# A change to a kernel

A Trainium2 kernel in raw Bass. Each change is traced through the code before it is run; then its result is given, and at the end why.

## The inputs

From the reference program:

~~~python
kernel_name = 'mk_early_fusion_d1_tok_img256_r4_17954a'
~~~

The reference program's inputs, by name, type and shape:

~~~text
x: float32 [16, 3, 224, 224]
txt: float32 [16, 512, 64]
L0_tok_W: float32 [64, 768]
L0_tok_b: float32 [64]
L0_attn_W_qkv: float32 [64, 192]
L0_attn_b_qkv: float32 [192]
L0_attn_W_out: float32 [64, 64]
L0_attn_b_out: float32 [64]
L0_ffn_hl_w: float32 [4, 16, 64]
L0_ffn_hl_b: float32 [4, 16]
L0_ffn_wq: float32 [4, 4, 16, 16]
L0_ffn_wk: float32 [4, 16, 16]
L0_ffn_wv: float32 [4, 16, 16]
L0_ffn_gate_w: float32 [4, 4, 64]
L0_ffn_gate_b: float32 [4, 4]
L0_ffn_ln_g: float32 [16]
L0_ffn_ln_b: float32 [16]
L0_ffn_fc1_w: float32 [16, 16]
L0_ffn_fc1_b: float32 [16]
L0_ffn_fc2_w: float32 [16, 16]
L0_ffn_fc2_b: float32 [16]
L0_ffn_fnorm_g: float32 [16]
L0_ffn_fnorm_b: float32 [16]
L0_ffn_fgate_w: float32 [4, 64]
~~~

## The kernel

This version passes the check below. Parts that the changes do not touch are left out, as marked.

~~~python
import numpy as np
from contextlib import ExitStack
import concourse.bass as bass
from concourse import mybir
from concourse.alu_op_type import AluOpType as ALU
ACT = mybir.ActivationFunctionType
AX = mybir.AxisListType
F32 = mybir.dt.float32
BF16 = mybir.dt.bfloat16
U8 = mybir.dt.uint8
P = 128
BATCH, CHANNELS, IMAGE, PATCH = 16, 3, 224, 16
GRID = IMAGE // PATCH
PATCHES = GRID * GRID
TEXT = 512
E = 64
SEQ = PATCHES + TEXT
TILES = -(-SEQ // P)
TAIL = SEQ - (TILES - 1) * P
PADDED = TILES * P
HEADS, EXPERTS, D = 4, 4, 16
PAIR = 2
PAIRS = BATCH // PAIR
KCHUNKS = CHANNELS * PATCH * PATCH // P
IMG_TAIL = PATCHES - P
TXT_HEAD = P - IMG_TAIL
BANK = 512
LN_EPS = 1e-5
DIV_EPS = 1e-7
NORM_EPS = 1e-12
INNER_EPS = 1e-8
MASKED = -1e30
RAWC = EXPERTS * (D + 1)
SELC = RAWC + EXPERTS * EXPERTS
def columns(parts):
    at, n = {}, 0
    for name, w in parts:
        at[name] = (n, n + w)
        n += w
    return at, n
# ... lines 41 to 45 left out
def packed(columns_of, total, parts):
    w = np.zeros((P, total), np.float32)
    for name, row, block in parts:
        lo, hi = columns_of[name]
        block = np.asarray(block)
        w[row:row + block.shape[0], lo:hi] = block.reshape(block.shape[0], hi - lo)
    return w
def layouts(inputs):
# ... lines 54 to 88 left out
    each = lambda name: rep(np.tile(w[name], HEADS))
    b1 = np.zeros((1, 2 * E), np.float32)
    b1[0, 0:E] = np.tile(w["L0_ffn_fc1_b"], HEADS)
    w3 = packed(W3, W3_COLS, (
        ("sel", 0, sel.reshape(P, HEADS * SELC)), ("f1", 0, f1.reshape(E, 2 * E)), ("f1", E, b1),
        ("f2", 0, f2.reshape(E, E)), ("f2", E, np.tile(w["L0_ffn_fc2_b"], HEADS)[None, :]),
# ... lines 95 to 98 left out
UNITS_S = []
# ... lines 100 to 104 left out
UNITS_M = []
# ... lines 106 to 112 left out
UNITS = len(UNITS_S)
assert UNITS == len(UNITS_M) == 22
SLOTS = HEADS * UNITS
PIECES = ((12, 0, 0, BANK),
# ... lines 117 to 125 left out
LAST_UNIT = [max(u for u, x in enumerate(UNITS_S) if x[0] == j) for j in range(TILES)]
Q_PARTS, K_PARTS = (1, 1, 2, 2, 1, 3), (1, 2, 1, 2, 3, 1)
PARTS = len(Q_PARTS)
KDIM = PARTS * D
MROWS = 3
MASK_LAG, OT_AT, SEL_AT = 1, 27, 35
MAX_STEPS = (
    "max_whole", "max1", "max_rest", "max2", "max3"
)
NORM_STEPS = (
    "a_sum", "a_mean", "a_centred", "a_var", "a_norm"
)
FF_STEPS = (
    "den_rec", "gate_logits", "gate_biased", "gate_max", "gate_sub", "gate_sum", "gate_den", "gate_rec",
    "mix_w", "mixture", "y_in", "y_sum", "y_mean", "y_centred", "y_var", "y_norm", "y_gain", "y_out",
    "fx_mask", "fc2", "z_in", "z_sum", "z_mean", "z_centred", "z_var", "z_norm", "z_gain", "z_out",
    "fg_logits", "fg_max", "fg_sub", "fg_sum", "fg_rec", "fgate"
)
STEPS = {step: (group, steps) for group, steps in (("max_steps", MAX_STEPS), ("norm_steps", NORM_STEPS), ("ff_steps", FF_STEPS))
         for step in steps}
def query_tile(i):
    return (0, TAIL) if i == 0 else (TAIL + (i - 1) * P, P)
def rows(tile):
    return P if tile < TILES - 1 else TAIL
def build(nc, a, out):
    ctx = ExitStack()
    with ctx:
        signals = {}
        def S(name):
            if name not in signals:
                signals[name] = ctx.enter_context(nc.semaphore(name))
            return signals[name]
        def sb(name, shape, dt=F32, stack=ctx):
            return stack.enter_context(nc.sbuf_tensor(name, shape, dt))
        H = sb("H", [P, BATCH, TILES, E])
        IDENT = sb("IDENT", [P, P])[:, :]
        IDB = sb("IDB", [P, P], BF16)
        MASKB = sb("MASKB", [P, P], BF16)
        W3S = sb("W3S", [P, W3_COLS])
        part3 = lambda name: W3S[:, W3[name][0]:W3[name][1]]
        HLT = part3("hlt")[0:E + 1, :]
        WQ = sb("WQ", [P, 2, P])
        WK = sb("WK", [P, 2 * E])
        HLD = WK[0:E + 1, E:2 * E]
        WV = sb("WV", [P, HEADS, 32])
        F1, F2, FGW = part3("f1"), part3("f2"), part3("fgw")
        SEL = part3("sel").rearrange("p (n c) -> p n c", n=HEADS)
        R = sb("R", [P, HEADS, TILES, D])
        GB = part3("gb").rearrange("p (n e) -> p n e", n=HEADS)
        LNG, LNB, FNG, FNB = (part3(name).rearrange("p (n d) -> p n d", n=HEADS) for name in ("lng", "lnb", "fng", "fnb"))
        NEG_HALF = sb("NEG_HALF", [P, HEADS * TILES])[:, :]
        PS = ctx.enter_context(nc.psum_tensor("PS", [P, 8, BANK], F32))
        first = ExitStack()
        W1S = sb("W1S", [P, W1_COLS], stack=first)
        WT, TOKB = W1S[:, 0:KCHUNKS * E].rearrange("p (c e) -> p c e", c=KCHUNKS), W1S[:, W1["tokb"][0]:W1["tokb"][1]]
        W2S = sb("W2S", [P, W2_COLS], stack=first)
        part2 = lambda name: W2S[:, W2[name][0]:W2[name][1]]
        X = sb("X", [P, 2, PAIR, KCHUNKS, PATCHES], stack=first)
        TOKT = sb("TOKT", [P, PATCHES], stack=first)
        WKBD = sb("WKBD", [P, P], stack=first)
        WQBD = sb("WQBD", [P, P], stack=first)
        VOBD = sb("VOBD", [P, P], stack=first)
        VOW = sb("VOW", [P, E], stack=first)
        BVW = sb("BVW", [P, E], stack=first)
        BVO = sb("BVO", [P, E], stack=first)
        BKQ = sb("BKQ", [P, 2], stack=first)
        CM = sb("CM", [P, 2], stack=first)
        XC = sb("XC", [P, PAIR * TILES, E], stack=first)
        SQ = sb("SQ", [P, PAIR * TILES, E], stack=first)
        XN = sb("XN", [P, 2, TILES, P], stack=first)
        XNT = sb("XNT", [P, PADDED], stack=first)
# ... lines 197 to 200 left out
        KKS = sb("KKS", [P, 1], stack=first)
        KKD = sb("KKD", [P, P], stack=first)
        GTB = sb("GTB", [P, P], stack=first)
        KV1 = sb("KV1", [P, E], stack=first)
        KVW = sb("KVW", [P, P + 2], stack=first)
        TMP = sb("TMP", [P, TILES, PAIR, E], stack=first)
        ST = sb("ST", [P, 9, TILES * PAIR], stack=first)
        (SUM, VAR, STD, RSTD, K2SE, RK, NQ, QLEN, FQ) = (ST[:, n, :] for n in range(9))
        EPS = sb("EPS", [P, 1], stack=first)
        SN = sb("SN", [P, 4], stack=first)
        first.close()
        PT = [sb(f"PT{j}", [P, EXPERTS, SEQ - j * P]) for j in range(TILES)]
        OT = sb("OT", [P, PADDED])
        RAW = sb("RAW", [P, HEADS, TILES, SELC])
        GL = sb("GL", [P, HEADS * TILES, EXPERTS, EXPERTS])
        MIXP = sb("MIXP", [P, HEADS * TILES, D, EXPERTS])
        Y = sb("Y", [P, HEADS * TILES, D])
        YC = sb("YC", [P, HEADS * TILES, D])
        FX = sb("FX", [P, TILES, HEADS, D])
        FM = sb("FM", [P, TILES, HEADS, D], BF16)
        FO = sb("FO", [P, TILES, HEADS, D])
        OUT = sb("OUT", [P, TILES, E])
        FXT = sb("FXT", [P, PADDED])
        FMT = sb("FMT", [E, PADDED], BF16)
        HXT = sb("HXT", [P, PADDED])
        S4 = sb("S4", [P, 6, HEADS * TILES, EXPERTS])
        QA = [sb(f"QA{p}", [P, HEADS * EXPERTS, SEQ], BF16) for p in range(2)]
        KA = [sb(f"KA{p}", [P, HEADS, SEQ], BF16) for p in range(2)]
        MT = [sb(f"MT{p}", [P, HEADS, SEQ], U8) for p in range(2)]
        VA = [sb(f"VA{p}", [P, TILES, HEADS, 32]) for p in range(2)]
        XFT = [sb(f"XFT{p}", [P, PADDED]) for p in range(2)]
# ... lines 232 to 234 left out
        QR = sb("QR", [P, SEQ])
# ... lines 236 to 238 left out
        MK = sb("MK", [P, SEQ], U8)
        NM = sb("NM", [P, TILES, HEADS * EXPERTS])
        NP = sb("NP", [P, 2, HEADS * EXPERTS])
        NR = sb("NR", [P, TILES, 8])
        NB = sb("NB", [P, 2, TILES, 3, 8], BF16)
        NT = [sb(f"NT{h}", [24, SEQ], BF16) for h in range(2)]
        AC = sb("AC", [P, TILES, E])
        AS = sb("AS", [P, TILES, E])
        AN = sb("AN", [P, TILES, E])
        FOT = FXT[0:E, :]
        RD, LG, EG, W4 = (S4[:, n, :, :] for n in range(4))
        FL, FE = (S4[:, n, 0:TILES, :] for n in (4, 5))
        S1 = sb("S1", [P, 20, HEADS * TILES])
        def it_static(it):
            return it if isinstance(it, int) else None
        def schedule(eng, iteration, its=range(-1, BATCH + 1), slots=None):
            def run(it, p):
                t = it_static(it)
                known = t is not None
                iteration(it, p,
                          C=not known or 0 <= t < BATCH,
                          M=not known or 0 <= t + 1 < BATCH,
                          A=not known or 0 <= t + 2 < BATCH,
                          D1=not known or 0 <= t - 1 < BATCH,
                          prev_a=not known or 0 <= t + 1 < BATCH,
                          first=known and t < 1, **({} if slots is None else {"slots": slots}))
            for it in its:
                run(it, it % 2)
        EARLY = {(3, 1): (0, 5), (4, 1): (5, 9), (5, 1): (9, 14), (6, 0): (14, 19), (6, 1): (19, 21),
                 (7, 0): (21, 27), (7, 1): (27, 42), (8, 0): (42, 65), (8, 1): (65, SLOTS)}
        def early(eng, iteration, step, half):
            if (step, half) in EARLY:
                schedule(eng, iteration, (-2,), range(*EARLY[step, half]))
        def apart(eng):
            eng.sem_inc(S("apart"), 1)
        def done(eng, step, times):
            group, steps = STEPS[step]
            eng.wait_ge(S(group), (times - 1) * len(steps) + steps.index(step) + 1)
        def at_least(eng, name, value):
            if isinstance(value, int) and value <= 0:
                return
            if name in STEPS:
                done(eng, name, value)
            else:
                eng.wait_ge(S(name), value)
        def halves(width):
            return ((0, width // 2), (width // 2, width))
        S_BANKS, M_BANKS, PV_BANK, MISC = (0, 1), (2, 3, 4), 5, 7
        def ring_bank(banks, p, slot):
            return banks[(slot + (p if SLOTS % len(banks) else 0)) % len(banks)]
        def bank_left(banks, it, p, slot):
            ring = len(banks)
            if slot >= ring:
                return it * SLOTS + slot - ring + 1
            last = max(x for x in range(SLOTS) if ring_bank(banks, 1 - p, x) == ring_bank(banks, p, slot))
            return (it - 1) * SLOTS + last + 1
        def first_out(it):
            return isinstance(it, int) and it == 1
        PROJ_HALF = (2, 0, 1)
        OUT_LAG, NORM_LAG = 0, 8
        PROJ_AT = (22, 27, 39, 42, 65, 73)
        V_AT, TURN_AT, RESID_AT = (3, 5), (18, 20), 21
        DEN_AT, MIX_AT, Y_AT = 16, 31, 33
        FX_AT, FC1_AT, FC2_AT, Z_AT = (49, 50), (51, 54), 60, 63
        FO_AT, FG_AT = (76, 78), 82
        MAX0_AT, MAX1_AT = 56, 11
        CLEARS, WIDE_CLEARS = 13, 3
        def known_first_heads(b):
            return isinstance(b, int) and b < HEADS
        TB = TILES * PAIR
        def pair(i):
            return H[:, i * PAIR:(i + 1) * PAIR, :, :].rearrange("p b t e -> p t b e")
        def pair_rows(i):
            return H[:, i * PAIR:(i + 1) * PAIR, :, :].rearrange("p b t e -> p (b t) e")
        def two_banks(bank, width=PADDED):
            return PS[:, bank:bank + 2, :].rearrange("p a n -> p (a n)")[:, 0:width]
        def per_token(x, width=E):
            return x.rearrange("p (t b o) -> p t b o", b=PAIR, o=1).broadcast_to((P, TILES, PAIR, width))
        def per_batch(x):
            return x.rearrange("p (b t o) -> p b t o", b=PAIR, o=1).broadcast_to((P, PAIR, TILES, E))
        def t2_part(lo, hi):
            return PS[:, 4:6, 0:TILES // 2 * (P + 2)].rearrange("p a (t n) -> p a t n", n=P + 2)[:, :, :, lo:hi]
        KK_AT, GT_AT, KVW_AT, Q4S_AT, T2_END = 0, 160, 320, 256, TILES // 2 * (P + 2)
        STEPS_FROM = -2
        block = ctx.enter_context(nc.Block())
        @block.sync
        def _(sp):
            sp.dma_start(W1S[:, :], a["w1"]).then_inc(S("w1_in"), 16)
            def patches(i):
                if i >= 2:
                    sp.wait_ge(S("tok_psum"), i - 1)
                sp.dma_start(X[:, i % 2, :, :, :], a["x"][i, :, :, :, :]).then_inc(S(f"x_in{i}"), 16)
            def txt(i):
                b = slice(i * PAIR, (i + 1) * PAIR)
                sp.dma_start(H[:, b, 2:TILES, :], a["txt"][:, b, 2:TILES, :]).then_inc(S(f"txt_in{i}"), 16)
                sp.dma_start(H[IMG_TAIL:P, b, 1, :], a["txt"][IMG_TAIL:P, b, 1, :]).then_inc(S(f"txt_in{i}"), 16)
# ... lines 335 to 341 left out
            def parts_in(b, p, half, first):
                h8, n2 = half * 8, half * 2
                sp.wait_ge(S("q3"), 6 * b + 2 * half + 4)
                if not first:
                    sp.wait_ge(S("scores"), (b - 2) * SLOTS + (half + 1) * SLOTS // 2)
                for r, (x, y) in enumerate(zip(Q_PARTS, K_PARTS)):
                    sp.dma_start(QA[p][r * D:(r + 1) * D, h8:h8 + 8, :], (Q1, Q2, Q3)[x - 1][:, half, :]
                                 ).then_inc(S(f"q_in{half}"), 16)
                for r, (x, y) in enumerate(zip(Q_PARTS, K_PARTS)):
                    sp.dma_start(KA[p][r * D:(r + 1) * D, n2:n2 + 2, :], (K1, K2B, K3)[y - 1][half * 32:half * 32 + 32, :]
                                 ).then_inc(S(f"k_in{half}"), 16)
            def max_in(b, p, half):
                sp.wait_ge(S("max_sbuf"), 2 * b + half + 1)
                sp.dma_start(QA[p][P - MROWS:P, half * 8:half * 8 + 8, :], NT[half][:, :]).then_inc(S(f"max_in{half}"), 16)
            def iteration(it, p, C, M, A, D1, prev_a, first):
                if prev_a:
                    parts_in(it + 1, 1 - p, 1, first)
                if C:
                    max_in(it, p, 1)
                if prev_a:
                    sp.wait_ge(S("cleared"), 7)
                    sp.wait_ge(S("pads"), 2 * (it + 1) + 2)
                    if not first:
                        sp.wait_ge(S("ot"), HEADS * it)
                    for e in range(EXPERTS):
                        sp.dma_start(MT[1 - p][32 * e:32 * e + D, :, :], MK[E:2 * E, :]).then_inc(S("pads_in"), 16)
                if A:
                    parts_in(it + 2, p, 0, it_static(it) in (-2, -1))
                if M:
                    max_in(it + 1, 1 - p, 0)
                if D1:
                    sp.wait_ge(S("out_made"), it)
                    b = it - 1
                    o = out[bass.ds(b, 1), :, :] if not isinstance(b, int) else out[b:b + 1, :, :]
                    sp.dma_start(o[:, 0:SEQ - TAIL, :].rearrange("o (t p) e -> p (o t) e", p=P), OUT[:, 0:TILES - 1, :]
                                 ).then_inc(S("out_dma"), 16)
                    sp.dma_start(o[:, SEQ - TAIL:SEQ, :].rearrange("o p e -> (o p) e"), OUT[0:TAIL, TILES - 1, :]
                                 ).then_inc(S("out_dma"), 16)
# ... lines 380 to 382 left out
        def _(pool):
# ... lines 384 to 387 left out
            def clear(first, end):
                for n in range(first, end):
                    pool.memset(*clears[n]).then_inc(S("cleared"), 1)
                    pool.wait_ge(S("cleared"), n + 1)
            def iteration(it, p, C, M, A, D1, prev_a, first, slots=range(SLOTS)):
                def mask(b, n, j):
                    r = rows(j)
                    units = [u for u, x in enumerate(UNITS_S) if x[0] == j and x[1] == j * P]
                    pool.wait_ge(S("exped"), b * SLOTS + n * UNITS + max(units) + 1)
                    apart(pool)
                    pool.affine_select(out=PT[j][0:r, :, 0:r], in_=PT[j][0:r, :, 0:r], pattern=[[0, EXPERTS], [1, r]],
                                       compare_op=ALU.is_ge, fill=0.0, base=0, channel_multiplier=-1
                                       ).then_inc(S("masked"), 1)
                for slot in slots:
                    if A:
                        b = it + 2
                        if slot == 8:
                            done(pool, "a_var", b + 1)
# ... lines 406 to 411 left out
                        if slot == 9 and it_static(it) == -1:
                            pool.wait_ge(S("a_rstd"), 2)
                            clear(CLEARS - 5, CLEARS)
                        for idx, at in enumerate(PROJ_AT):
                            if slot == at + OUT_LAG + 3:
                                half, c = PROJ_HALF[idx // 2], idx % 2
                                lo, hi = halves(SEQ)[c]
# ... lines 419 to 423 left out
                                apart(pool)
                                pool.tensor_scalar(mid, src, 1.0, 0.0, ALU.mult, ALU.add).then_inc(S("q2"), 1)
                                pool.wait_ge(S("q2"), 6 * b + idx + 1)
                                pool.tensor_tensor(low, src, mid, ALU.subtract).then_inc(S("q3"), 1)
                                if half == 2:
                                    pool.wait_ge(S("q3"), 6 * b + idx + 1)
                    if D1:
                        b = it - 1
                        if slot == DEN_AT + 1:
                            pool.wait_ge(S("raw"), HEADS * (b + 1))
                            done(pool, "den_rec", b + 1)
                            pool.tensor_tensor(GL[:, :, :, :].rearrange("p k g e -> p k e g"), RAW[:, :, :, RAWC:SELC].rearrange("p n t (e g) -> p (n t) e g", e=EXPERTS),
                                               RD.rearrange("p k (e o) -> p k e o", o=1).broadcast_to((P, HEADS * TILES, EXPERTS, EXPERTS)),
                                               ALU.mult).then_inc(S("gate_parts"), 1)
                        for n in range(HEADS):
                            if slot == DEN_AT + 9 + n:
                                done(pool, "mix_w", b + 1)
                                k6 = slice(n * TILES, (n + 1) * TILES)
                                pool.tensor_tensor(MIXP[:, k6, :, :].rearrange("p k d e -> p k e d"),
                                                   RAW[:, n, :, 0:RAWC].rearrange("p t (e c) -> p t e c", e=EXPERTS)[:, :, :, 0:D],
                                                   W4[:, k6, :].rearrange("p k (e o) -> p k e o", o=1).broadcast_to((P, TILES, EXPERTS, D)),
                                                   ALU.mult).then_inc(S("mixed"), 1)
                        for name, at, v in (("y", Y_AT + 4, 6), ("z", Z_AT + 4, 12)):
                            if slot == at:
                                done(pool, f"{name}_var", b + 1)
                                apart(pool)
                                pool.tensor_scalar(S1[:, v, :], S1[:, v - 1, :], 1.0 / D, INNER_EPS, ALU.mult, ALU.add
                                                   ).then_inc(S(f"{name}_eps"), 1)
                                pool.wait_ge(S(f"{name}_eps"), b + 1)
                                pool.tensor_tensor(S1[:, v + 1, :], S1[:, v, :], NEG_HALF, ALU.pow).then_inc(S(f"{name}_rstd"), 1)
                        if slot == SLOTS - 1:
                            done(pool, "fgate", b + 1)
                            if not first_out(it):
                                pool.wait_ge(S("out_dma"), 32 * b)
                            pool.tensor_tensor(OUT[:, :, :].rearrange("p t (n d) -> p (t n) d", n=HEADS),
                                               FO[:, :, :, :].rearrange("p t n d -> p (t n) d"),
                                               FE.rearrange("p t (n o) -> p (t n) o", o=1).broadcast_to((P, HEADS * TILES, D)),
                                               ALU.mult).then_inc(S("out_gated"), 1)
                            pool.wait_ge(S("out_gated"), b + 1)
                            pool.tensor_tensor(OUT[:, :, :], OUT[:, :, :], H[:, bass.ds(b, 1), :, :].rearrange("p o t e -> p (o t) e"),
                                               ALU.add).then_inc(S("out_made"), 1)
                    for n in range(-1, HEADS):
                        for j in range(TILES):
# ... lines 467 to 478 left out
            for step in range(STEPS_FROM, PAIRS + 1):
                nx, back = step + 1, step - 1
                if 0 <= nx < PAIRS:
                    pool.wait_ge(S("rstd"), nx + 1)
                    at_least(pool, "gt_psum", nx - 1)
                    pool.tensor_tensor(XN[:, nx % 2, :, :].rearrange("p t (b e) -> p b t e", b=PAIR),
                                       XC[:, :, :].rearrange("p (b t) e -> p b t e", b=PAIR), per_batch(RSTD),
                                       ALU.mult).then_inc(S("xn"), 1)
                    pool.wait_ge(S("w_bvo"), 1)
                    pool.tensor_tensor(pair(nx), pair(nx),
# ... lines 489 to 499 left out
        def _(act):
            def iteration(it, p, C, M, A, D1, prev_a, first, slots=range(SLOTS)):
                def exponentials(slot):
                    n, u = divmod(slot, UNITS)
                    j, lo, w, e0, ne = UNITS_S[u]
                    count = it * SLOTS + slot
                    r = rows(j)
                    act.wait_ge(S("scores"), count + 1)
                    if UNITS_S[u - 1][0] != j or u == 0:
                        at_least(act, "summed", (it * HEADS + n - 1) * TILES + j + 1)
                    act.activation(PT[j][0:r, e0:e0 + ne, lo - j * P:lo - j * P + w],
                                   PS[0:r, ring_bank(S_BANKS, p, slot), 0:ne * w].rearrange("p (e w) -> p e w", e=ne),
                                   ACT.Exp).then_inc(S("exped"), 1)
                def raw(b, n):
                    act.wait_ge(S("raw_psum"), b * HEADS + n + 1)
                    if n == 0:
                        at_least(act, "mixed", HEADS * b)
                    act.copy(RAW[:, n, :, :], PS[:, 7, 0:TILES * SELC].rearrange("p (t c) -> p t c", t=TILES)).then_inc(S("raw"), 1)
                def maxima(b, half):
                    act.wait_ge(S("max_psum"), 2 * b + half + 1)
                    at_least(act, f"max_in{half}", 16 * b)
                    act.copy(NT[half][:, :], PS[0:24, 7, 0:SEQ // 2].bitcast(BF16)).then_inc(S("max_sbuf"), 1)
                for slot in slots:
# ... lines 523 to 533 left out
                    if A:
# ... lines 535 to 543 left out
                        if slot == RESID_AT + OUT_LAG and known_first_heads(b):
                            act.wait_ge(S("resid_psum"), b + 1)
                            act.copy(R[:, b, :, :], PS[:, MISC, 0:TILES * D].rearrange("p (t d) -> p t d", t=TILES)).then_inc(S("resid"), 1)
                        for idx, at in enumerate(PROJ_AT):
                            if slot == at + OUT_LAG:
# ... lines 549 to 552 left out
                                if half == 0:
                                    act.wait_ge(S("pads"), 2 * b + c + 1)
                                act.copy(QR[:, lo:hi], PS[:, MISC, 0:hi - lo]).then_inc(S("q_out"), 1)
                            if slot == at + OUT_LAG + 1:
                                half, c = PROJ_HALF[idx // 2], idx % 2
# ... lines 558 to 563 left out
                                dst, src = (Q1[:, half, lo:hi], QR[:, lo:hi]) if half < 2 else (K1[:, lo:hi], QR[0:E, lo:hi])
                                act.wait_ge(S("q_out"), 6 * b + idx + 1)
                                act.copy(dst, src).then_inc(S("q1"), 1)
                    if M:
                        for c, at in enumerate(V_AT):
# ... lines 569 to 575 left out
                    if D1:
                        b = it - 1
                        if slot == DEN_AT + 5:
                            done(act, "gate_sub", b + 1)
                            act.activation(EG, LG, ACT.Exp).then_inc(S("gate_exp"), 1)
                        for name, at in (("y", Y_AT + 2), ("z", Z_AT + 2)):
                            if slot == at:
                                done(act, f"{name}_centred", b + 1)
                                act.activation(GL[:, :, :, :].rearrange("p k e g -> p k (e g)"), YC[:, :, :], ACT.Square
                                               ).then_inc(S(f"{name}_squared"), 1)
                        for c, at in enumerate(FX_AT):
                            if slot == at + OUT_LAG:
                                lo, hi = halves(PADDED)[c]
                                act.wait_ge(S("fxt_psum"), 2 * b + c + 1)
                                act.copy(FXT[0:E, lo:hi], PS[0:E, 7, 0:hi - lo]).then_inc(S("fxt"), 1)
                        for c, at in enumerate(FO_AT):
                            if slot == at + OUT_LAG:
# ... lines 593 to 599 left out
            act.dma_start(W2S[:, :], a["w2"]).then_inc(S("w2_in"), 16)
            act.dma_start(W3S[:, :], a["w3"]).then_inc(S("w3_in"), 16)
            for step in range(STEPS_FROM, PAIRS + 1):
                tk, nx, mid, back = step + 2, step + 1, step, step - 1
                MID, BACK = 0 <= mid < PAIRS, 0 <= back
# ... lines 605 to 612 left out
                if 0 <= nx < PAIRS:
                    act.wait_ge(S("centred"), nx + 1)
                    at_least(act, "var", nx)
                    act.activation(SQ[:, :, :], XC[:, :, :], ACT.Square).then_inc(S("squared"), 1)
                if BACK:
                    act.wait_ge(S("gt_psum"), back + 1)
# ... lines 619 to 665 left out
        def _(dve):
            def stage(ins, name):
                ins.then_inc(S(STEPS[name][0] if name in STEPS else name), 1)
            def iteration(it, p, C, M, A, D1, prev_a, first, slots=range(SLOTS)):
                def maximum(b, slot):
                    n, u = divmod(slot, UNITS)
                    i, lo, w, e0, ne = UNITS_M[u]
                    r = query_tile(i)[1]
                    heads = slice(n * EXPERTS + e0, n * EXPERTS + e0 + ne)
                    dst = NM[0:r, i, heads] if lo == 0 else NP[0:r, i - (TILES - 2), heads]
                    dve.wait_ge(S("max_scores"), b * SLOTS + slot + 1)
                    dve.tensor_reduce(dst, PS[0:r, ring_bank(M_BANKS, 1 - p, slot), 0:ne * w].rearrange("p (e w) -> p e w", e=ne), AX.X, ALU.max,
                                      negate=True).then_inc(S("maxed"), 1)
# ... lines 679 to 697 left out
                def sums(b, n, q):
                    dve.wait_ge(S("summed"), (b * HEADS + n + 1) * TILES)
                    dve.wait_ge(S("pads_in"), 16 * EXPERTS * (b + 1))
                    at_least(dve, "raw_psum", b * HEADS + n)
                    stage(dve.tensor_tensor(OT[:, 0:SEQ], PS[:, PV_BANK:PV_BANK + 2, :].rearrange("p a w -> p (a w)")[:, 0:SEQ],
                                            MT[q][:, n, :], ALU.mult), "ot")
                def inner_norm(name, b, slot, at, src, v, gain, bias, dst):
                    k24 = HEADS * TILES
                    s1 = lambda x: S1[:, x, :].rearrange("p (k o) -> p k o", o=1).broadcast_to((P, k24, D))
                    if slot == at:
                        done(dve, f"{name}_in", b + 1)
                        stage(dve.reduce_sum(S1[:, v - 3, :], src, AX.X), f"{name}_sum")
                    if slot == at:
                        done(dve, f"{name}_sum", b + 1)
                        stage(dve.tensor_scalar(S1[:, v - 2, :], S1[:, v - 3, :], 1.0 / D, None, ALU.mult), f"{name}_mean")
                    if slot == at + 1:
                        done(dve, f"{name}_mean", b + 1)
                        stage(dve.tensor_tensor(YC[:, :, :], src, s1(v - 2), ALU.subtract), f"{name}_centred")
                    if slot == at + 3:
                        dve.wait_ge(S(f"{name}_squared"), b + 1)
                        stage(dve.reduce_sum(S1[:, v - 1, :], GL[:, :, :, :].rearrange("p k e g -> p k (e g)"), AX.X), f"{name}_var")
                    if slot == at + NORM_LAG:
                        dve.wait_ge(S(f"{name}_rstd"), b + 1)
                        stage(dve.tensor_tensor(YC[:, :, :], YC[:, :, :], s1(v + 1), ALU.mult), f"{name}_norm")
                    if slot == at + NORM_LAG + 1:
                        done(dve, f"{name}_norm", b + 1)
                        stage(dve.tensor_tensor(YC[:, :, :], YC[:, :, :], gain[:, 0:1, :].broadcast_to((P, k24, D)), ALU.mult), f"{name}_gain")
                    if slot == at + NORM_LAG + 2:
                        done(dve, f"{name}_gain", b + 1)
                        stage(dve.tensor_tensor(dst, YC[:, :, :] if name == "z" else YC[:, :, :].rearrange("p (n t) d -> p n t d", n=HEADS),
                                                bias[:, 0:1, :].broadcast_to((P, k24, D)) if name == "z" else
                                                bias[:, 0:1, :].rearrange("p o (t d) -> p o t d", t=1).broadcast_to((P, HEADS, TILES, D)),
                                                ALU.add), f"{name}_out")
                for slot in slots:
# ... lines 732 to 744 left out
                    if A:
# ... lines 746 to 749 left out
                            if it_static(it) == -2:
                                dve.wait_ge(S("h2_done"), 1)
                            stage(dve.reduce_sum(S1[:, 0, 0:TILES], h, AX.X), "a_sum")
                        if slot == 2:
                            done(dve, "a_sum", b + 1)
                            stage(dve.tensor_scalar(S1[:, 16, 0:TILES], S1[:, 0, 0:TILES], 1.0 / E, None, ALU.mult), "a_mean")
                        if slot == 3:
                            done(dve, "a_mean", b + 1)
                            stage(dve.tensor_tensor(AC[:, :, :], h, s1(16), ALU.subtract), "a_centred")
                        if slot == 6:
                            dve.wait_ge(S("a_squared"), b + 1)
                            stage(dve.reduce_sum(S1[:, 1, 0:TILES], AS[:, :, :], AX.X), "a_var")
                        if slot == 9:
                            dve.wait_ge(S("a_rstd"), b + 1)
                            stage(dve.tensor_tensor(AN[:, :, :], AC[:, :, :], s1(3), ALU.mult), "a_norm")
# ... lines 765 to 769 left out
                                top = Q1[:, half, lo:hi] if half < 2 else K1[:, lo:hi]
                                dve.wait_ge(S("q1"), 6 * b + idx + 1)
                                stage(dve.tensor_tensor(QR[0:r, lo:hi], QR[0:r, lo:hi], top, ALU.subtract), "q_rest")
                        for c, at in enumerate(PROJ_AT[:2]):
                            if slot == at + OUT_LAG + 3:
                                lo, hi = halves(SEQ)[c]
                                at_least(dve, "pads_in", 16 * EXPERTS * b)
                                stage(dve.tensor_scalar(MK[E:2 * E, lo:hi], QR[E:2 * E, lo:hi], 0.0, None, ALU.not_equal), "pads")
                    if D1:
                        b = it - 1
                        k24 = HEADS * TILES
# ... lines 781 to 783 left out
                            stage(dve.reciprocal(RD, RAW[:, :, :, 0:RAWC].rearrange("p n t (e c) -> p (n t) e c", e=EXPERTS)[:, :, :, D]), "den_rec")
                        if slot == DEN_AT + 3:
                            dve.wait_ge(S("gate_parts"), b + 1)
                            stage(dve.reduce_sum(LG, GL[:, :, :, :], AX.X), "gate_logits")
                        if slot == DEN_AT + 3:
                            done(dve, "gate_logits", b + 1)
                            stage(dve.tensor_tensor(LG.rearrange("p (n t) g -> p n t g", n=HEADS), LG.rearrange("p (n t) g -> p n t g", n=HEADS),
                                                    GB[:, :, :].rearrange("p n (t g) -> p n t g", t=1).broadcast_to((P, HEADS, TILES, EXPERTS)),
                                                    ALU.add), "gate_biased")
                        if slot == DEN_AT + 4:
                            done(dve, "gate_biased", b + 1)
                            stage(dve.reduce_max(S1[:, 17, :], LG, AX.X), "gate_max")
                        if slot == DEN_AT + 4:
                            done(dve, "gate_max", b + 1)
                            stage(dve.tensor_tensor(LG, LG, bc4(17), ALU.subtract), "gate_sub")
# ... lines 799 to 802 left out
                            stage(dve.tensor_tensor(W4, EG, RD, ALU.mult), "gate_den")
# ... lines 804 to 809 left out
                            stage(dve.tensor_tensor(W4, W4, bc4(19), ALU.mult), "mix_w")
# ... lines 811 to 815 left out
                            dve.wait_ge(S("resid"), HEADS)
                            stage(dve.tensor_tensor(Y[:, :, :], Y[:, :, :], R[:, :, :, :].rearrange("p n t d -> p (n t) d"), ALU.add), "y_in")
                        inner_norm("y", b, slot, Y_AT, Y[:, :, :], 6, LNG, LNB, FX[:, :, :, :].rearrange("p t n d -> p n t d"))
                        if slot == Y_AT + NORM_LAG + 3:
                            done(dve, "y_out", b + 1)
                            stage(dve.tensor_scalar(FM[:, :, :, :], FX[:, :, :, :], 0.0, None, ALU.not_equal), "fx_mask")
                        for c, at in enumerate(FX_AT):
                            if slot == at + OUT_LAG:
                                lo, hi = halves(PADDED)[c]
                                dve.wait_ge(S("fxt"), 2 * b + c + 1)
                                stage(dve.tensor_scalar(FMT[:, lo:hi], FXT[0:E, lo:hi], 0.0, None, ALU.not_equal), "fxt_mask")
                        for c, at in enumerate(FC1_AT):
                            if slot == at + 1:
                                lo, hi = halves(PADDED)[c]
                                dve.wait_ge(S("fc1_psum"), 2 * b + c + 1)
                                dve.wait_ge(S("fxt_mask"), 2 * b + c + 1)
                                stage(dve.scalar_tensor_tensor(HXT[0:E, lo:hi], PS[0:E, MISC, 0:hi - lo], 0.0, FMT[:, lo:hi],
                                                               ALU.max, ALU.mult), "hxt")
                        if slot == FC2_AT + 1:
                            dve.wait_ge(S("fc2_psum"), b + 1)
                            done(dve, "fx_mask", b + 1)
                            flat = lambda x: x[:, :, :, :].rearrange("p t n d -> p (t n d)")
                            stage(dve.tensor_tensor(Y[:, :, :].rearrange("p k d -> p (k d)"), PS[:, MISC, 0:TILES * E], flat(FM), ALU.mult), "fc2")
                        if slot == FC2_AT + 2:
                            done(dve, "fc2", b + 1)
                            stage(dve.tensor_tensor(Y[:, :, :], Y[:, :, :], FX[:, :, :, :].rearrange("p t n d -> p (t n) d"), ALU.add), "z_in")
# ... lines 842 to 863 left out
            def attention_weights():
                dve.wait_ge(S("w2_in"), 16)
                dve.wait_ge(S("zeroed"), 3)
                wkq = part2("wkq").rearrange("p (a c) -> p a c", a=2)
                dve.reduce_sum(CM[:, :], wkq, AX.X).then_inc(S("w_mean"), 1)
                dve.wait_ge(S("w_mean"), 1)
                dve.tensor_scalar(CM[:, :], CM[:, :], 1.0 / E, None, ALU.mult).then_inc(S("w_mean"), 1)
                dve.wait_ge(S("w_mean"), 2)
                for n, w in enumerate((WKBD, WQBD)):
# ... lines 873 to 904 left out
            for step in range(STEPS_FROM, PAIRS + 1):
                nx, mid, back = step + 1, step, step - 1
                NORM, MID, BACK = 0 <= nx < PAIRS, 0 <= mid < PAIRS, 0 <= back
# ... lines 908 to 980 left out
        def _(pe):
# ... lines 982 to 985 left out
                def side_bank(name, count):
                    at_least(pe, last_taken[0], last_taken[1])
                    last_taken[:] = [name, count]
                def side(width):
                    return PS[:, MISC, 0:width]
                def scores(slot):
                    n, u = divmod(slot, UNITS)
                    j, lo, w, e0, ne = UNITS_S[u]
                    r = rows(j)
                    if slot % (SLOTS // 2) == 0:
                        pe.wait_ge(S(f"max_in{n // 2}"), 16 * (it + 1))
                    at_least(pe, "exped", bank_left(S_BANKS, it, p, slot))
                    h0 = n * EXPERTS + e0
                    pe.matmul(PS[0:r, ring_bank(S_BANKS, p, slot), 0:ne * w], KA[p][:, n, j * P:j * P + r],
                              QA[p][:, h0:h0 + ne, lo:lo + w], start=True, stop=True).then_inc(S("scores"), 1)
# ... lines 1001 to 1037 left out
                def to_tokens(b, n, part):
                    if part == 0:
                        side_bank("raw", b * HEADS + n + 1)
                        pe.wait_ge(S("ot"), b * HEADS + n + 1)
                    for t in range(part * TILES // 2, (part + 1) * TILES // 2):
                        mm = pe.matmul(side(TILES * SELC)[:, t * SELC:(t + 1) * SELC], OT[:, t * P:(t + 1) * P], SEL[:, n, :],
                                       start=True, stop=True)
                    if part == 1:
                        mm.then_inc(S("raw_psum"), 1)
                def turn_maxima(b, half):
                    side_bank("max_sbuf", 2 * b + half + 1)
                    done(pe, "max3", 2 * b + half + 1)
                    bank = PS[0:24, MISC, 0:SEQ // 2].bitcast(BF16)
                    apart(pe)
                    for i in range(TILES):
                        s0, r = query_tile(i)
                        mm = pe.transpose(bank[:, s0:s0 + r], NB[0:r, half, i, :, :], IDB[0:r, 0:r])
                    mm.then_inc(S("max_psum"), 1)
                def turn(src, t0, t1):
                    for t in range(t0, t1):
                        mm = pe.transpose(side(BANK)[0:E, (t - t0) * P:(t - t0 + 1) * P], src(t), IDENT)
                    return mm
# ... lines 1060 to 1154 left out
            def tokens(i):
                pe.wait_ge(S("w1_in"), 16)
                pe.wait_ge(S(f"x_in{i}"), 16)
                at_least(pe, "img_in_h", 2 * i)
                for c in range(KCHUNKS):
                    for b in range(PAIR):
                        mm = pe.matmul(PS[b * E:(b + 1) * E, 7, 0:PATCHES], WT[:, c, :], X[:, i % 2, b, c, :],
                                       start=(c == 0), stop=(c == KCHUNKS - 1))
                mm.then_inc(S("tok_psum"), 1)
            def turn_image(i):
                pe.wait_ge(S("ident_in"), 16)
                pe.wait_ge(S("tokt"), i + 1)
                pe.transpose(PS[:, 7, 2 * P:3 * P], TOKT[:, 0:P], IDENT)
                pe.transpose(PS[0:IMG_TAIL, 7, 3 * P:4 * P], TOKT[:, P:PATCHES], IDENT).then_inc(S("img_psum"), 1)
            def attention_weights():
                pe.wait_ge(S("w2_in"), 16)
                pe.matmul(PS[:, 6, 0:E], part2("wvt")[0:E, :], part2("wout")[0:E, :], start=True, stop=True)
                pe.matmul(PS[:, 6, E:2 * E], part2("bv")[0:E, :], part2("wout")[0:E, :], start=True, stop=True)
                pe.matmul(PS[:, 6, 2 * E:2 * E + 2], part2("centre"), part2("bkq"), start=True, stop=True).then_inc(S("w_made"), 1)
            def main_weights():
                hl = part2("hl")[0:E, :]
                pe.matmul(PS[0:E + 1, 0, 0:256], hl, part2("bq")[0:E, :], start=True, stop=True)
                pe.matmul(PS[0:E + 1, 0, 256:384], hl, part2("bkv")[0:E, :], start=True, stop=True).then_inc(S("w_main_psum"), 1)
            def attention_step(step):
                tk, mid, back = step + 2, step, step - 1
                MID, BACK = 0 <= mid < PAIRS, 0 <= back
# ... lines 1181 to 1258 left out
def kernel(**inputs):
# ... lines 1260 to 1265 left out
    for name, v in layouts(inputs).items():
        v = np.ascontiguousarray(v)
        arrays["in_" + name] = v
        aps[name] = nc.dram_tensor("in_" + name, v.shape, _mybir.dt.from_np(v.dtype), kind="ExternalInput").ap()
    out = nc.dram_tensor("out_0", (BATCH, SEQ, E), _mybir.dt.float32, kind="ExternalOutput").ap()
# ... lines 1271 to 1274 left out
~~~

## The check

Each version is built for the chip and then run in the instruction-level simulator with its race detector on. The run must end, and the outputs must be finite and agree with the reference within bounds. A version can fail by a data race, a semaphore race, a deadlock, NaN or inf, wrong values, a read of memory that it has not written, or a refusal by the build. The simulator fills memory that was never written with NaN and refuses most reads of bytes that still belong to an earlier tile. The race detector takes semaphore waits and drains, with what follows from them, as order. Queue order serves between TensorE's matmuls and transposes, except in the row-tile case below; on another engine it does not order a compute instruction's write after an earlier compute instruction's read, whatever the distance. It also counts as data races, when nothing orders them, two engines on one PSUM bank and 32-partition quadrant, reads included; two matmuls from different row tiles of one tiling mode into one bank and quadrant; and two Pool instructions in which different Q7 cores both read or both write the same 16 partitions, the cores being counted from each operand's start partition. A wait on an engine's compute instruction covers its earlier compute instructions. Most reads of SBUF or PSUM bytes last written under another tensor's name are refused, padding included.

## Change 1, to the kernel above

~~~diff
--- before.py
+++ after.py
@@ -133,12 +133,12 @@
     "max_whole", "max1", "max_rest", "max2", "max3"
 )
 NORM_STEPS = (
-    "a_sum", "a_mean", "a_centred", "a_var", "a_norm"
+    "a_sum", "a_centred", "a_var", "a_norm"
 )
 FF_STEPS = (
-    "den_rec", "gate_logits", "gate_biased", "gate_max", "gate_sub", "gate_sum", "gate_den", "gate_rec",
-    "mix_w", "mixture", "y_in", "y_sum", "y_mean", "y_centred", "y_var", "y_norm", "y_gain", "y_out",
-    "fx_mask", "fc2", "z_in", "z_sum", "z_mean", "z_centred", "z_var", "z_norm", "z_gain", "z_out",
+    "den_rec", "gate_logits", "gate_max", "gate_sub", "gate_sum", "gate_den", "gate_rec",
+    "mix_w", "mixture", "y_in", "y_sum", "y_centred", "y_var", "y_norm", "y_gain", "y_out",
+    "fc2", "z_in", "z_sum", "z_centred", "z_var", "z_norm", "z_gain", "z_out",
     "fg_logits", "fg_max", "fg_sub", "fg_sum", "fg_rec", "fgate"
 )
 STEPS = {step: (group, steps) for group, steps in (("max_steps", MAX_STEPS), ("norm_steps", NORM_STEPS), ("ff_steps", FF_STEPS))
@@ -212,12 +212,11 @@
         PT = [sb(f"PT{j}", [P, EXPERTS, SEQ - j * P]) for j in range(TILES)]
         OT = sb("OT", [P, PADDED])
         RAW = sb("RAW", [P, HEADS, TILES, SELC])
-        GL = sb("GL", [P, HEADS * TILES, EXPERTS, EXPERTS])
+        GL = sb("GL", [P, HEADS * TILES, EXPERTS, EXPERTS + 1])
         MIXP = sb("MIXP", [P, HEADS * TILES, D, EXPERTS])
         Y = sb("Y", [P, HEADS * TILES, D])
         YC = sb("YC", [P, HEADS * TILES, D])
         FX = sb("FX", [P, TILES, HEADS, D])
-        FM = sb("FM", [P, TILES, HEADS, D], BF16)
         FO = sb("FO", [P, TILES, HEADS, D])
         OUT = sb("OUT", [P, TILES, E])
         FXT = sb("FXT", [P, PADDED])
@@ -399,6 +398,11 @@
                                        compare_op=ALU.is_ge, fill=0.0, base=0, channel_multiplier=-1
                                        ).then_inc(S("masked"), 1)
                 for slot in slots:
+                    if slot == 10 and it_static(it) == -1:
+                        pool.wait_ge(S("w3_in"), 16)
+                        for n in range(HEADS):
+                            pool.tensor_copy(GL[:, n * TILES:(n + 1) * TILES, :, EXPERTS:EXPERTS + 1].rearrange("p t g o -> p t (g o)"),
+                                             GB[:, n:n + 1, :].broadcast_to((P, TILES, EXPERTS))).then_inc(S("gate_bias"), 1)
                     if A:
                         b = it + 2
                         if slot == 8:
@@ -412,6 +416,12 @@
                         if slot == 9 and it_static(it) == -1:
                             pool.wait_ge(S("a_rstd"), 2)
                             clear(CLEARS - 5, CLEARS)
+                        for c, at in enumerate(PROJ_AT[:2]):
+                            if slot == at + OUT_LAG + 2:
+                                lo, hi = halves(SEQ)[c]
+                                pool.wait_ge(S("q_out"), 6 * b + c + 1)
+                                at_least(pool, "pads_in", 16 * EXPERTS * b)
+                                pool.tensor_scalar(MK[E:2 * E, lo:hi], QR[E:2 * E, lo:hi], 0.0, None, ALU.not_equal).then_inc(S("pads"), 1)
                         for idx, at in enumerate(PROJ_AT):
                             if slot == at + OUT_LAG + 3:
                                 half, c = PROJ_HALF[idx // 2], idx % 2
@@ -432,7 +442,7 @@
                         if slot == DEN_AT + 1:
                             pool.wait_ge(S("raw"), HEADS * (b + 1))
                             done(pool, "den_rec", b + 1)
-                            pool.tensor_tensor(GL[:, :, :, :].rearrange("p k g e -> p k e g"), RAW[:, :, :, RAWC:SELC].rearrange("p n t (e g) -> p (n t) e g", e=EXPERTS),
+                            pool.tensor_tensor(GL[:, :, :, 0:EXPERTS].rearrange("p k g e -> p k e g"), RAW[:, :, :, RAWC:SELC].rearrange("p n t (e g) -> p (n t) e g", e=EXPERTS),
                                                RD.rearrange("p k (e o) -> p k e o", o=1).broadcast_to((P, HEADS * TILES, EXPERTS, EXPERTS)),
                                                ALU.mult).then_inc(S("gate_parts"), 1)
                         for n in range(HEADS):
@@ -443,6 +453,12 @@
                                                    RAW[:, n, :, 0:RAWC].rearrange("p t (e c) -> p t e c", e=EXPERTS)[:, :, :, 0:D],
                                                    W4[:, k6, :].rearrange("p k (e o) -> p k e o", o=1).broadcast_to((P, TILES, EXPERTS, D)),
                                                    ALU.mult).then_inc(S("mixed"), 1)
+                        for c, at in enumerate(FX_AT):
+                            if slot == at + 1:
+                                lo, hi = halves(PADDED)[c]
+                                pool.wait_ge(S("fxt"), 2 * b + c + 1)
+                                at_least(pool, "hxt", 2 * (b - 1) + c + 1)
+                                pool.tensor_scalar(FMT[:, lo:hi], FXT[0:E, lo:hi], 0.0, None, ALU.not_equal).then_inc(S("fxt_mask"), 1)
                         for name, at, v in (("y", Y_AT + 4, 6), ("z", Z_AT + 4, 12)):
                             if slot == at:
                                 done(pool, f"{name}_var", b + 1)
@@ -581,7 +597,7 @@
                         for name, at in (("y", Y_AT + 2), ("z", Z_AT + 2)):
                             if slot == at:
                                 done(act, f"{name}_centred", b + 1)
-                                act.activation(GL[:, :, :, :].rearrange("p k e g -> p k (e g)"), YC[:, :, :], ACT.Square
+                                act.activation(AS[:, :, :].rearrange("p t (n d) -> p (t n) d", n=HEADS), YC[:, :, :], ACT.Square
                                                ).then_inc(S(f"{name}_squared"), 1)
                         for c, at in enumerate(FX_AT):
                             if slot == at + OUT_LAG:
@@ -707,15 +723,12 @@
                     if slot == at:
                         done(dve, f"{name}_in", b + 1)
                         stage(dve.reduce_sum(S1[:, v - 3, :], src, AX.X), f"{name}_sum")
-                    if slot == at:
+                    if slot == at + 1:
                         done(dve, f"{name}_sum", b + 1)
-                        stage(dve.tensor_scalar(S1[:, v - 2, :], S1[:, v - 3, :], 1.0 / D, None, ALU.mult), f"{name}_mean")
-                    if slot == at + 1:
-                        done(dve, f"{name}_mean", b + 1)
-                        stage(dve.tensor_tensor(YC[:, :, :], src, s1(v - 2), ALU.subtract), f"{name}_centred")
+                        stage(dve.scalar_tensor_tensor(YC[:, :, :], s1(v - 3), -1.0 / D, src, ALU.mult, ALU.add), f"{name}_centred")
                     if slot == at + 3:
                         dve.wait_ge(S(f"{name}_squared"), b + 1)
-                        stage(dve.reduce_sum(S1[:, v - 1, :], GL[:, :, :, :].rearrange("p k e g -> p k (e g)"), AX.X), f"{name}_var")
+                        stage(dve.reduce_sum(S1[:, v - 1, :], AS[:, :, :].rearrange("p t (n d) -> p (t n) d", n=HEADS), AX.X), f"{name}_var")
                     if slot == at + NORM_LAG:
                         dve.wait_ge(S(f"{name}_rstd"), b + 1)
                         stage(dve.tensor_tensor(YC[:, :, :], YC[:, :, :], s1(v + 1), ALU.mult), f"{name}_norm")
@@ -750,12 +763,9 @@
                             if it_static(it) == -2:
                                 dve.wait_ge(S("h2_done"), 1)
                             stage(dve.reduce_sum(S1[:, 0, 0:TILES], h, AX.X), "a_sum")
-                        if slot == 2:
+                        if slot == 3:
                             done(dve, "a_sum", b + 1)
-                            stage(dve.tensor_scalar(S1[:, 16, 0:TILES], S1[:, 0, 0:TILES], 1.0 / E, None, ALU.mult), "a_mean")
-                        if slot == 3:
-                            done(dve, "a_mean", b + 1)
-                            stage(dve.tensor_tensor(AC[:, :, :], h, s1(16), ALU.subtract), "a_centred")
+                            stage(dve.scalar_tensor_tensor(AC[:, :, :], s1(0), -1.0 / E, h, ALU.mult, ALU.add), "a_centred")
                         if slot == 6:
                             dve.wait_ge(S("a_squared"), b + 1)
                             stage(dve.reduce_sum(S1[:, 1, 0:TILES], AS[:, :, :], AX.X), "a_var")
@@ -770,11 +780,6 @@
                                 top = Q1[:, half, lo:hi] if half < 2 else K1[:, lo:hi]
                                 dve.wait_ge(S("q1"), 6 * b + idx + 1)
                                 stage(dve.tensor_tensor(QR[0:r, lo:hi], QR[0:r, lo:hi], top, ALU.subtract), "q_rest")
-                        for c, at in enumerate(PROJ_AT[:2]):
-                            if slot == at + OUT_LAG + 3:
-                                lo, hi = halves(SEQ)[c]
-                                at_least(dve, "pads_in", 16 * EXPERTS * b)
-                                stage(dve.tensor_scalar(MK[E:2 * E, lo:hi], QR[E:2 * E, lo:hi], 0.0, None, ALU.not_equal), "pads")
                     if D1:
                         b = it - 1
                         k24 = HEADS * TILES
@@ -784,14 +789,10 @@
                             stage(dve.reciprocal(RD, RAW[:, :, :, 0:RAWC].rearrange("p n t (e c) -> p (n t) e c", e=EXPERTS)[:, :, :, D]), "den_rec")
                         if slot == DEN_AT + 3:
                             dve.wait_ge(S("gate_parts"), b + 1)
+                            dve.wait_ge(S("gate_bias"), HEADS)
                             stage(dve.reduce_sum(LG, GL[:, :, :, :], AX.X), "gate_logits")
-                        if slot == DEN_AT + 3:
+                        if slot == DEN_AT + 4:
                             done(dve, "gate_logits", b + 1)
-                            stage(dve.tensor_tensor(LG.rearrange("p (n t) g -> p n t g", n=HEADS), LG.rearrange("p (n t) g -> p n t g", n=HEADS),
-                                                    GB[:, :, :].rearrange("p n (t g) -> p n t g", t=1).broadcast_to((P, HEADS, TILES, EXPERTS)),
-                                                    ALU.add), "gate_biased")
-                        if slot == DEN_AT + 4:
-                            done(dve, "gate_biased", b + 1)
                             stage(dve.reduce_max(S1[:, 17, :], LG, AX.X), "gate_max")
                         if slot == DEN_AT + 4:
                             done(dve, "gate_max", b + 1)
@@ -816,14 +817,6 @@
                             dve.wait_ge(S("resid"), HEADS)
                             stage(dve.tensor_tensor(Y[:, :, :], Y[:, :, :], R[:, :, :, :].rearrange("p n t d -> p (n t) d"), ALU.add), "y_in")
                         inner_norm("y", b, slot, Y_AT, Y[:, :, :], 6, LNG, LNB, FX[:, :, :, :].rearrange("p t n d -> p n t d"))
-                        if slot == Y_AT + NORM_LAG + 3:
-                            done(dve, "y_out", b + 1)
-                            stage(dve.tensor_scalar(FM[:, :, :, :], FX[:, :, :, :], 0.0, None, ALU.not_equal), "fx_mask")
-                        for c, at in enumerate(FX_AT):
-                            if slot == at + OUT_LAG:
-                                lo, hi = halves(PADDED)[c]
-                                dve.wait_ge(S("fxt"), 2 * b + c + 1)
-                                stage(dve.tensor_scalar(FMT[:, lo:hi], FXT[0:E, lo:hi], 0.0, None, ALU.not_equal), "fxt_mask")
                         for c, at in enumerate(FC1_AT):
                             if slot == at + 1:
                                 lo, hi = halves(PADDED)[c]
@@ -833,9 +826,8 @@
                                                                ALU.max, ALU.mult), "hxt")
                         if slot == FC2_AT + 1:
                             dve.wait_ge(S("fc2_psum"), b + 1)
-                            done(dve, "fx_mask", b + 1)
-                            flat = lambda x: x[:, :, :, :].rearrange("p t n d -> p (t n d)")
-                            stage(dve.tensor_tensor(Y[:, :, :].rearrange("p k d -> p (k d)"), PS[:, MISC, 0:TILES * E], flat(FM), ALU.mult), "fc2")
+                            stage(dve.scalar_tensor_tensor(Y[:, :, :].rearrange("p k d -> p (k d)"), FX[:, :, :, :].rearrange("p t n d -> p (t n d)"), 0.0,
+                                                           PS[:, MISC, 0:TILES * E], ALU.not_equal, ALU.mult), "fc2")
                         if slot == FC2_AT + 2:
                             done(dve, "fc2", b + 1)
                             stage(dve.tensor_tensor(Y[:, :, :], Y[:, :, :], FX[:, :, :, :].rearrange("p t n d -> p (t n) d"), ALU.add), "z_in")
~~~

### Trace

1. Hunks in order.
 - Step tables: `a_mean`, `gate_biased`, `y_mean`, `fx_mask` and `z_mean` leave.
 - `GL` gains a fifth column and `FM` goes.
 - Pool at slot 10 of it=-1 copies `GB` into `GL` column 4, semaphore `gate_bias`.
 - Pool takes over `MK`/`pads` at slots 24 and 29.
 - `gate_parts` writes `GL[..., 0:EXPERTS]`.
 - Pool takes over `FMT`/`fxt_mask` at slots 50 and 51.
 - ACT squares into `AS`, and `y_var`/`z_var` read `AS`.
 - The centred steps fuse the mean, for y, z and a.
 - The DVE `pads` block goes; `gate_logits` sums five columns after `gate_bias`.
 - DVE `fx_mask` and `fxt_mask` go; `fc2` tests `FX` directly.

2. Do the step counts match the instructions issued? `done` waits for `(times - 1) * len(steps) + index + 1`. NORM has four names, issued at DVE slots 1 (or nearby), 3, 6 and 9, in list order. In FF, `gate_logits` is at 19, `gate_max` and `gate_sub` at 20, `y_sum` 33, `y_centred` 34, `y_var` 36, `y_norm` to `y_out` 41 to 43, `fc2` 61, `z_in` 62, `z_sum` 63, `z_centred` 64. That is the list's order, and each removed name loses exactly one `stage`. Parts of `iteration` are left out, so a hidden use of a removed name cannot be read; no printed line keeps one.

3. `GL` column 4: HEADS*TILES = 24 rows, EXPERTS 4, so `[P,24,4,5]`. Four copies each write `[P,6,4]` from `GB[:, n:n+1, :]` broadcast over 6. Rows n*6 to n*6+5 follow the (n t) order of `LG`, as the deleted addition did. The regroup `(g o)` has o of size 1, which only drops a dimension. `DVE` waits `gate_bias` for HEADS = 4 and sums 5 values, giving logits plus bias. `pool.wait_ge(S("w3_in"), 16)` covers the source.

4. Could `GL` at it=-1 still be first-phase bytes in use? `GL` lies after `first.close()`, so it may overlay those tensors. At slot 9 the Pool has run `pool.wait_ge(S("a_rstd"), 2)`. That increment follows `a_var` of b=1, which DVE issues in iteration -1 after its attention loop, and `a_var` waits `a_squared` from ACT. PE's last results had to be taken by those engines. The wait stands one slot before the copies, so they come after. Details of `attention_step` are left out.

5. Later trips on `GL`: `gate_parts` touches columns 0 to 3 only, and ACT no longer writes `GL`, so the bias persists for all 16 batches. Overwriting the products of b-1 is guarded by `done(pool, "den_rec", b + 1)`, a DVE instruction later than the previous `gate_logits`.

6. `MK` on the Pool. For c=0, slot 24, `q_out` >= 6b+1; c=1, slot 29, 6b+2: these are the ACT copies idx 0 and 1, half 2. DVE's in-place `q_rest` on `QR[0:r, ...]` for half 2 pairs with `K1` and `QR[0:E]`, so it stays in rows 0..63 while the Pool reads 64..127. ACT's next overwrite has `act.wait_ge(S("pads"), 2 * b + c + 1)` for half 0. The DMA waits `pads` 2*(it+1)+2, and the write waits `pads_in` 64*b. At b=0 that is skipped; b=1 needs 64, b=15 needs 960, which SP issues in iteration 13.

7. Cores: the operand starts at partition 64, so its core 0 reads rows 64..79, while a full-height `q2` read of `QR` uses core 4 there. Is that pair unordered? For half 0, ACT writes `QR` after `pads`, then `q_out`, `q1`, `q_rest`, and Pool consumes it at slot 42; ordered by that chain. In the other direction, `pads` of b+1 waits a fresh ACT copy of `QR`, which must follow the Pool's earlier reads; that exact wait is in left-out lines. Input and output both start at 64, so the split agrees inside the instruction.

8. Does blocking the Pool at slot 24 close a cycle? SP in iteration it needs `q3` of batch it+1 (done last trip), `max_sbuf` 2it+2 (half 1, started near `MAX1_AT` = 11), and `ot` HEADS*it. The Pool already waited `raw` HEADS*(b+1) with b=it-1 at slot 17, which follows that `ot`. Nothing printed makes those need Pool work past slot 24. In iteration -2 the slots 24 and 29 fall in early ranges (21,27) and (27,42).

9. `FMT`: Pool slot 50 waits `fxt` 2b+1, and slot 51 waits 2b+2. ACT copies at 49 and 50. DVE `hxt` at 52 and 55 waits `fxt_mask` 2b+c+1. Overwrite guard: `hxt` >= 2(b-1)+c+1, which is the same half of the previous batch; at b=0 the value is -1 or 0 and returns. `FXT`'s reuse as `FOT` at slots 76 and 78 comes after hxt, fc2 and z, so after the Pool's read.

10. Pool operands: `tensor_scalar` over SBUF only, fp32 to U8 or BF16, no PSUM, which meets the Trainium skill's PSUM page that GpSimd cannot touch PSUM. Existing Pool `tensor_scalar` calls carry `apart(pool)` and two operations; these have neither. What `apart` serves is not printed, and the Trainium skill does not say; some doubt remains there.

11. `AS` shared by a, y and z. ACT writes near slots 4 to 5, then 35, then 65; DVE reads at 6, 36, 66. The y write waits `y_centred`, which DVE issues after `a_var`; the z write waits `z_centred`, after `y_var`. Next trip's `a_squared` needs `a_centred`, after `z_var`. Shape `[P,24,16]` is flat-equal to `YC`, and `y_var` reads the same flat rows.

12. Fused centring: (sum * -1/16) + src and (sum * -1/64) + h; powers of two, so the value equals the old subtraction. `S1` row 3 serves `a_rstd` and `y_sum`: `a_norm` reads at slot 9, `y_sum` writes at 33, `y_centred` reads at 34, and the next `a_rstd` follows a later `a_var`. `done(..., "y_sum")` orders the read.

13. `fc2`: (FX != 0) * PSUM, one PSUM input, 384 columns each, as the VectorE limit of one PSUM tensor asks. `done fx_mask` went; is `y_out` still waited for? DVE passed `fxt_mask`, behind Pool, behind ACT `fxt`, behind PE's turn of `FX`, which must follow `y_out`. That closes the read.

14. Space: `GL` grows by 384 bytes and `FM` frees 768, a net shrink. Tensors after `FM` slide by 384 bytes; the first-phase extent cannot be formed from the printed lines.

15. Forecast: a pass. The riskiest new access is the Pool's read of `QR[E:2E]` with its shifted cores, closed by ACT's wait on `pads` before the next `QR` copy. The remaining risk is a builder objection to the new Pool `tensor_scalar` calls or a clash in left-out lines.

Verdict before the run: it passes the check (chance of passing: 72 in 100).

### Result

The version was refused by the build.

~~~text
AssertionError: tensor_scalar on nc.gpsimd: op0=not_equal and op1=bypass must each be one of bypass, add, subtract, mult, max, min, is_equal, is_gt, is_ge, is_le, is_lt, the Pool engine's TENSOR_SCALAR op set (neuron-cc: NCC_IXCG966 "Instruction engine check failed (Pool)"; a bit-vector op pair is a Vector-engine-only form there, NCC_IBIR766). not_equal and the bit-vector ops run on nc.vector.tensor_scalar; divide, pow, mod and abs_max on neither engine's tensor_scalar
  line 270, in early: schedule(eng, iteration, (-2,), range(*EARLY[step, half]))
  line 265, in schedule: run(it, it % 2)
  line 257, in run: iteration(it, p,
  line 424, in iteration: pool.tensor_scalar(MK[E:2 * E, lo:hi], QR[E:2 * E, lo:hi], 0.0, None, ALU.not_equal).then_inc(S("pads"), 1)
~~~

## Trying a fix

The message says that a Pool `tensor_scalar` was given op0=not_equal and op1=bypass, and that not_equal is outside the Pool's op set. Line 424 is the new `MK` mask. Lines 270, 265 and 257 only show how `early` reached it, in iteration -2. Change 1 moved this comparison from `dve` to `pool` and kept `ALU.not_equal`. The moved `FMT` mask has the same slip and would be refused next. A repair has to supply the same 0/1 mask from ops that the Pool has. `(x is_equal 0.0) is_equal 0.0` gives 1 for nonzero and 0 for zero, both zeros included. It keeps both masks on the Pool and their waits and counts unchanged, whereas moving them back would undo the change. The `fc2` test is on `dve` and is another instruction, so it stays.

~~~diff
--- before.py
+++ after.py
@@ -422,5 +422,5 @@
                                 pool.wait_ge(S("q_out"), 6 * b + c + 1)
                                 at_least(pool, "pads_in", 16 * EXPERTS * b)
-                                pool.tensor_scalar(MK[E:2 * E, lo:hi], QR[E:2 * E, lo:hi], 0.0, None, ALU.not_equal).then_inc(S("pads"), 1)
+                                pool.tensor_scalar(MK[E:2 * E, lo:hi], QR[E:2 * E, lo:hi], 0.0, 0.0, ALU.is_equal, ALU.is_equal).then_inc(S("pads"), 1)
                         for idx, at in enumerate(PROJ_AT):
                             if slot == at + OUT_LAG + 3:
@@ -459,5 +459,5 @@
                                 pool.wait_ge(S("fxt"), 2 * b + c + 1)
                                 at_least(pool, "hxt", 2 * (b - 1) + c + 1)
-                                pool.tensor_scalar(FMT[:, lo:hi], FXT[0:E, lo:hi], 0.0, None, ALU.not_equal).then_inc(S("fxt_mask"), 1)
+                                pool.tensor_scalar(FMT[:, lo:hi], FXT[0:E, lo:hi], 0.0, 0.0, ALU.is_equal, ALU.is_equal).then_inc(S("fxt_mask"), 1)
                         for name, at, v in (("y", Y_AT + 4, 6), ("z", Z_AT + 4, 12)):
                             if slot == at:
~~~

A pass is expected. Both ops are in the printed Pool set, and the second comparison inverts the first, so `MK` and `FMT` keep their values. No semaphore count, operand or byte total moves. The refusal came early in the build, so later faults may have been hidden: the `fc2` form with `ALU.not_equal`, the U8 output on the Pool, the missing `apart(pool)`, or a race on `GL` or on the shifted cores over `QR`. Chance of passing: 77 in 100.

The patched version failed with a data race.

~~~text
RaceCondition: Serialization hazard (Pool instruction with Q7 core 4 reading SBUF partitions 64-79 then Pool instruction with Q7 core 0 reading SBUF partitions 64-79): the earlier instruction is Pool instruction #50 and engine Pool is only synchronized with Pool instructions through #49 when the current instruction issues; two Q7 cores both reading, or both writing, the same 16 SBUF partitions at the same time can corrupt data and hang the Pool engine (seen on trn2 hardware). Make the Pool engine wait for the earlier instruction's completion before it issues the current one.
Earlier instruction:
I-854 :  PL TensorTensor wait:S[h_vo]>=6 out=[dt.float32@H_set+3840:[[6144, 128], [64, 6], [384, 2], [1, 64]]] in=[dt.float32@H_set+3840:[[6144, 128], [64, 6], [384, 2], [1, 64]], dt.float32@TMP_set:[[768, 128], [1, 768]]] op=AluOpType.add  update:S[h2_done]++1
Current instruction:
[cut]
~~~

### A second try, on top of the first

The first cause was right: that refusal is gone, and a race that it hid shows. Pool instruction #50, I-854, adds into `H` over 128 partitions, so its core 4 reads 64-79. The current instruction is cut, but its core 0 reads 64-79, so its operand starts at 64: very likely the moved `MK` mask on `QR[E:2 * E]`. Its waits reach the Pool only through #49. Trace step 7 compared only accesses to `QR`, yet these operands lie in different tensors. Every full-height neighbour, earlier or later, is exposed. Starting the mask at partition 0 gives 64-79 to core 4 throughout; only rows 64-127 of `MK` are sent. Rows 0-63 of `QR` are rewritten by `q_rest`, so the mask must wait for that. `FMT` already starts at 0.

~~~diff
--- before.py
+++ after.py
@@ -418,9 +418,9 @@
                             clear(CLEARS - 5, CLEARS)
                         for c, at in enumerate(PROJ_AT[:2]):
-                            if slot == at + OUT_LAG + 2:
+                            if slot == at + OUT_LAG + 3:
                                 lo, hi = halves(SEQ)[c]
-                                pool.wait_ge(S("q_out"), 6 * b + c + 1)
+                                pool.wait_ge(S("q_rest"), 6 * b + c + 1)
                                 at_least(pool, "pads_in", 16 * EXPERTS * b)
-                                pool.tensor_scalar(MK[E:2 * E, lo:hi], QR[E:2 * E, lo:hi], 0.0, 0.0, ALU.is_equal, ALU.is_equal).then_inc(S("pads"), 1)
+                                pool.tensor_scalar(MK[:, lo:hi], QR[:, lo:hi], 0.0, 0.0, ALU.is_equal, ALU.is_equal).then_inc(S("pads"), 1)
                         for idx, at in enumerate(PROJ_AT):
                             if slot == at + OUT_LAG + 3:
~~~

Full-height operands share one core split, so neither side of the mask conflicts. `q_rest` follows `q1` and `q_out`, so both row halves of `QR` are settled, and the next ACT copy waits `pads`. Slot 25 or 30 also holds `q2`, whose completion wait covers the mask. Sizes and counts stay. Risks are a hidden use of `MK` rows 0-63, first-phase bytes under them, and later faults that the run did not reach. Chance of passing: 72 in 100.

The patched version passed the check.

The check passes, so the refusal and the Q7-core race are both gone; this was not run on a chip. The patch cures both faults and keeps both masks on the Pool. It gives up the `MK` mask's overlap with `q_rest`. The later slot was not tested apart from the wait. "Every full-height neighbour" goes too far: one whose completion the Pool has waited for is safe. That `q_rest` spares rows 64-127 and counts one per `idx` rests on left-out lines.

## Why change 1 failed

The rule that decides the refusal is the builder's: the Pool and Vector engines accept different ALU ops in `tensor_scalar`, and `not_equal` is Vector's alone. Before the change all three printed `not_equal` masks stood on `dve`, which kept them inside it.

The refusal hid a second fault. Two Pool instructions in flight together must not have different Q7 cores read, or write, the same 16 partitions. The cores are counted from each operand's start partition, so the rule compares partitions, not tensors, and an unrelated tensor counts. Pool queue order does not part the two; a wait for the earlier one's completion, or the same split in both, does. On `dve` the `MK` mask used no Q7 core at all.

On a chip. The build refuses this version, so no program exists and nothing reaches a chip.

The trace in hindsight. Step 10 went wrong. It passed the calls as "`tensor_scalar` over SBUF only, fp32 to U8 or BF16, no PSUM". Memory and dtype were tested; that Pool accepts `ALU.not_equal` was assumed. Its doubt went to the missing `apart(pool)` and the second operation; the patched version has two operations and still no `apart(pool)`, and it passes.

The printed code gave the cue: every printed `not_equal` in the first kernel stands on `dve`, while Pool's printed `tensor_scalar` calls use only `ALU.mult, ALU.add`. The diff moved the op to another engine twice, so it needed a check for that engine. Steps 6 and 9 traced those two lines for order alone.

Step 7 saw the shifted cores but asked only about other accesses to `QR`, and step 15 called the risk "closed by ACT's wait on `pads`". That wait protects the bytes of `QR`. It does nothing about an earlier Pool instruction on another tensor that is still in flight, and the race was reported against such an instruction. The second instruction is cut from the message. That it is the mask is inferred from its core and from the pass after the mask's start was moved.

To carry over. When a change moves an instruction from Vector to Pool, check its ALU ops against the Pool op set for that instruction as well as its memories and dtypes. `not_equal` is outside Pool's `tensor_scalar` set, and a pair of `is_equal` against 0.0 expresses the same mask. Then compare its start partitions with those of the Pool instructions around it, whatever tensors they touch: where different cores would both read, or both write, the same 16 partitions, the two instructions need a completion wait or an explicit drain between them, or operands that start at the same partition.
